# A change to a kernel

A Trainium2 kernel in raw Bass. Each change is traced through the code before it is run; then its result is given, and at the end why.

## The inputs

From the reference program:

~~~python
kernel_name = 'mk_seq_preln_d1_jaxref_r4_864439'
_drawn_inputs = setup_inputs
def setup_inputs(seed: int=0):
    np.random.seed(seed)
    _w = jnp.asarray
    def _L0_attn_setup():
        import jax, jax.numpy as jnp
        import numpy as np
        EPS = 1e-08
        def elu_feature_map(x):
            return jax.nn.elu(x) + 1.0
        key = jax.random.key(seed)
        ks = jax.random.split(key, 5)
        B, S, D = (2, 1024, 256)
        scale = 1.0 / np.sqrt(D).astype(np.float32)
        x = jax.random.normal(ks[0], (B, S, D), dtype=jnp.float32)
        Wq = jax.random.normal(ks[1], (D, D), dtype=jnp.float32) * scale
        Wk = jax.random.normal(ks[2], (D, D), dtype=jnp.float32) * scale
        Wv = jax.random.normal(ks[3], (D, D), dtype=jnp.float32) * scale
        Wo = jax.random.normal(ks[4], (D, D), dtype=jnp.float32) * scale
        return {'x': x, 'Wq': Wq, 'Wk': Wk, 'Wv': Wv, 'Wo': Wo}
    _L0_attn_in = _L0_attn_setup()
    def _L0_ffn_setup():
        import jax, jax.numpy as jnp
        import numpy as np
        E, H, I = (8, 256, 128)
        NG, TKG, TOPK = (4, 2, 4)
        SCALE = 2.5
        def _mlp(x, wg, wu, wd):
            return jax.nn.silu(x @ wg) * (x @ wu) @ wd
        key = jax.random.key(seed)
        ks = jax.random.split(key, 8)
        s = 0.02
        return {'hidden_states': jax.random.normal(ks[0], (32, 64, H), jnp.float32), 'gate_w': jax.random.normal(ks[1], (E, H), jnp.float32) * np.float32(np.sqrt(2.0 / H)), 'correction_bias': jnp.zeros((E,), jnp.float32), 'Wg': jax.random.normal(ks[2], (E, H, I), jnp.float32) * s, 'Wu': jax.random.normal(ks[3], (E, H, I), jnp.float32) * s, 'Wd': jax.random.normal(ks[4], (E, I, H), jnp.float32) * s, 'Wg_s': jax.random.normal(ks[5], (H, I), jnp.float32) * s, 'Wu_s': jax.random.normal(ks[6], (H, I), jnp.float32) * s, 'Wd_s': jax.random.normal(ks[7], (I, H), jnp.float32) * s}
    _L0_ffn_in = _L0_ffn_setup()
    _d = {'L0_attn_x': _L0_attn_in['x'], 'L0_attn_Wq': _L0_attn_in['Wq'], 'L0_attn_Wk': _L0_attn_in['Wk'], 'L0_attn_Wv': _L0_attn_in['Wv'], 'L0_attn_Wo': _L0_attn_in['Wo'], 'L0_ffn_gate_w': _L0_ffn_in['gate_w'], 'L0_ffn_correction_bias': _L0_ffn_in['correction_bias'], 'L0_ffn_Wg': _L0_ffn_in['Wg'], 'L0_ffn_Wu': _L0_ffn_in['Wu'], 'L0_ffn_Wd': _L0_ffn_in['Wd'], 'L0_ffn_Wg_s': _L0_ffn_in['Wg_s'], 'L0_ffn_Wu_s': _L0_ffn_in['Wu_s'], 'L0_ffn_Wd_s': _L0_ffn_in['Wd_s']}
    _x0 = _d['L0_attn_x']
    _d['L0_attn_x'] = jax.random.normal(jax.random.fold_in(jax.random.key(seed), 1), (16, 512, 256), dtype=_x0.dtype)
    del _x0
    return _d
def setup_inputs(seed=0):
    import zlib
    import numpy as np
    out = dict(_drawn_inputs(seed))
    spreads = {'L0_ffn_correction_bias': (0.0, 0.8)}
    factors = {'L0_attn_Wq': 4.311,
     'L0_ffn_gate_w': 4.889,
     'L0_ffn_Wg': 3.602,
     'L0_ffn_Wu': 3.56,
     'L0_ffn_Wd': 3.563,
     'L0_ffn_Wg_s': 4.876,
     'L0_ffn_Wu_s': 4.775,
     'L0_ffn_Wd_s': 4.799}
    for name, (base, spread) in spreads.items():
        noise = np.random.default_rng([zlib.crc32(name.encode()), seed]).standard_normal(out[name].shape)
        drawn = base * np.exp(spread * noise) if base else spread * noise
        out[name] = jnp.asarray(drawn.astype(out[name].dtype))
    for name, factor in factors.items():
        out[name] = (out[name] * factor).astype(out[name].dtype)
    return out
~~~

## The kernel

This version passes the check below. Parts that the changes do not touch are left out, as marked.

~~~python
import concourse.bass as bass
from concourse import mybir
from contextlib import ExitStack
import numpy as np
B, S, D = 16, 512, 256
H, DH = 16, 16
E, FF = 8, 128
GROUPS, TOP_GROUPS, TOP_K = 4, 2, 4
ROUTE_SCALE = 2.5
LN_EPS, ATT_EPS, ROUTE_EPS = 1e-5, 1e-8, 1e-20
P = 128
SUBS = S // P
RG = P // SUBS
KC = D // P
MH = P // DH
PAIRS = H // 2
PER_G = E // GROUPS
SLOTS = E + 1
HALF = SUBS // 2
ET, HR, CW, SM, XB = 3, 3, 4, 8, 3
BANKS = 6
WARM = 16
BEGIN, END = 3, B
STEP = {
# ... lines 25 to 56 left out
FIRST = {
# ... lines 58 to 65 left out
        up.3.0 k_turn.1.2
        """,
    "ACT": """
        piece.0.0 piece.1.0 turn.1.0 turn.0.0 piece.3.0 piece.2.0 k.0.0 q.0.0 k.1.0 piece.4.0 q_split.0.0
        v.1.0 q.1.0 mask.1.0 piece.5.0 v.0.0 mask.3.0 ln1_apply.0.1 k_turn.0.0 mask.5.0 mask.7.0 k_turn.1.0
        turn.0.1 turn.1.1 wide.0.0 q_split.1.0 piece.7.0 mask.9.0 mask.11.0 mask.15.0 mask.13.0 wide.1.0
        k.0.1 q.0.1 piece.6.0 q_split.0.1 at.0.0 piece.8.0 mask.1.1 at.1.0 mask.3.1 q.1.1 k.1.1 wide.0.1
        mask.5.1 k_turn.1.1 v.1.1 mask.7.1 k_turn.0.1 v.0.1 q_split.1.1 mask.11.1 turn.2.0 mask.9.1 turn.3.0
        piece.9.0 ln1_apply.0.2 mask.15.1 gate.0.0 mask.13.1 gate.1.0 turn.0.2 turn.1.2 route.0.0 gate.2.0
        k.0.2 q.0.2 wide.1.1 q_split.0.2 split.0.0 k_split.0.2 k.1.2 v.1.2 k_turn.0.2 at.0.1 at.1.1 v.0.2
        k_split.1.2 q.1.2 split.1.0 split.2.0 gate.3.0 gate.4.0 gate.5.0 k_turn.1.2 split.4.0 split.5.0
        split.3.0 wide.1.2 q_split.1.2
        """,
    "POOL": """
        rstd1.0.0 piece.1.0 piece.2.0 rstd1.0.1 piece.3.0 piece.4.0 mask.1.0 piece.5.0 qk.0.0 mask.3.0
        mask.7.0 mask.5.0 qk.1.0 piece.7.0 mask.11.0 mask.9.0 mask.15.0 mask.13.0 at.0.0 qk.0.1 at.1.0
        mask.3.1 mask.1.1 piece.8.0 mask.5.1 rstd2.0.0 mask.7.1 qk.1.1 rstd1.0.2 piece.9.0 mask.15.1
        mask.9.1 mask.13.1 mask.11.1 k_split.0.2 split.0.0 piece.6.0 weigh.1.0 qk.0.2 split.1.0 weigh.2.0
        qk.1.2 at.1.1 split.2.0 at.0.1 weigh.4.0 weigh.5.0 weigh.3.0 rstd2.0.1
        """,
    "DVE": """
# ... lines 87 to 95 left out
        ln2_apply.0.1 blocks.1.1 mask.7.2 mask.6.2 ln1_stats.0.3 gate.8.0 q_split.1.2 gate.7.0
        """,
    "SP": """
        load_x.0.0 consts.0.0 piece.0.0 piece.1.0 piece.3.0 piece.2.0 load_x.0.1 piece.5.0 piece.9.0
        piece.4.0 piece.6.0 load_x.0.2 piece.7.0 small.0.0 piece.8.0 cw_store.0.0 cw_load.0.0 cw_load.1.0
        cw_load.2.0 cw_load.4.0 load_x.0.3 cw_load.3.0
        """,
}
LAST = {
# ... lines 105 to 147 left out
BANK = {
# ... lines 149 to 158 left out
BANKED = ("turn", "v", "k", "q", "k_turn", "state", "scores", "o", "wo", "router", "gate", "up")
def entries(text):
    return [(name, int(i), int(n)) for name, i, n in (entry.split(".") for entry in text.split())]
def program(engine):
    step = entries(STEP[engine])
    middle = [(name, i, t - lag) for t in range(BEGIN, END) for name, i, lag in step if 0 <= t - lag < B]
    return entries(FIRST[engine]) + middle + entries(LAST[engine])
def slot_weights(i, b):
    return (i + 1) % SLOTS if b == B - 1 else i
def fills(name, i):
    if name == "scores":
        return [("scores", 4 * i + g) for g in range(4)]
    if name == "values":
        return [("o", i // 2)] if i % 2 == 0 else []
    return [(name, i)] if name in BANKED else []
def nth(engine, names, per=1):
    count, table = 0, {}
    for name, i, b in program(engine):
        if name in names:
            count += per
            table[name, i, b] = count
    return table
def nth_of(engine, name, i, per=1):
    batches = [b for other, j, b in program(engine) if (other, j) == (name, i)]
    return {b: per * (n + 1) for n, b in enumerate(batches)}
def fill_counts():
    count, table = 0, {}
    for name, i, b in program("PE"):
        if name == "scores":
            for g in range(4):
                count += 1
                table["scores", 4 * i + g, b] = count
        elif name in BANKED or name in ("values", "inter"):
            count += 1
            table[name, i, b] = count
    return table
def bank_uses():
    count, table = [0] * BANKS, {}
    for name, i, b in program("PE"):
        for use in fills(name, i):
            count[BANK[use]] += 1
            table[use + (b,)] = count[BANK[use]]
    return table
FILLED, USES = fill_counts(), bank_uses()
TURNED = [{b for name, j, b in program("PE") if (name, j) == part} for part in (("turn", 0), ("turn", 2), ("k_turn", 0))]
def linear_attention_moe(nc, x, w_qkvo, w_gate_up, w_down, w_router, bias, consts, out):
    f32, f32r = mybir.dt.float32, mybir.dt.float32r
    ALU, ACT, AX = mybir.AluOpType, mybir.ActivationFunctionType, mybir.AxisListType
    ctx = ExitStack()
    with ctx:
        def sb(name, shape, dt=f32):
            return ctx.enter_context(nc.sbuf_tensor(name, shape, dt))
        def ps(name, shape):
            return ctx.enter_context(nc.psum_tensor(name, shape, f32))
        def sem(name):
            return ctx.enter_context(nc.semaphore(name))
        wa_hi, wa_lo = (sb(f"wa_{n}", [P, KC, 4 * D], f32r) for n in ("hi", "lo"))
        wg_hi, wg_lo = (sb(f"wg_{n}", [P, SLOTS, 2, KC, FF], f32r) for n in ("hi", "lo"))
        wd_hi, wd_lo = (sb(f"wd_{n}", [P, SLOTS, D], f32r) for n in ("hi", "lo"))
        wr = sb("wr", [P, KC, RG])
        bias_sb = sb("bias_sb", [P, E])
        cst = sb("cst", [P, CONST_COLS])
# ... lines 221 to 228 left out
        x_mid = [sb(f"x_mid{i}", [P, SUBS, D]) for i in range(2)]
        xa_hi, xa_lo = (sb(f"xa_{n}", [P, KC, S], f32r) for n in ("hi", "lo"))
        at_hi, at_lo = (sb(f"at_{n}", [P, KC, S], f32r) for n in ("hi", "lo"))
        num_t = sb("num_t", [P, KC, S])
        norm2 = num_t[:, :, :].rearrange("p k (a d) -> p (k a) d", d=D)
        xt_hi, xt_lo = ([sb(f"xt_{n}{i}", [P, KC, S], f32r) for i in range(2)] for n in ("hi", "lo"))
# ... lines 235 to 238 left out
        k_hi, k_lo = (sb(f"k_{n}", [P, KC, S], f32r) for n in ("hi", "lo"))
        q_hi, q_lo = (sb(f"q_{n}", [P, 2, S], f32r) for n in ("hi", "lo"))
# ... lines 241 to 251 left out
        minus_mean, veps1, rstd1, shift1 = (sb(n, [P, SUBS]) for n in ("minus_mean", "veps1", "rstd1", "shift1"))
        veps2, rstd2 = (sb(n, [P, SUBS]) for n in ("veps2", "rstd2"))
        compare = sb("compare", [P, S // DH, DH + 1])
        def compared(n):
            return compare[:, 0:SUBS * n, 0:2 * n].rearrange("p (s a) (t b) -> p s a t b", s=SUBS, t=2)
# ... lines 257 to 266 left out
        cw_all = sb("cw_all", [P, CW, S])
        et = sb("et", [P, ET, S])
        h_hi, h_lo = (sb(f"h_{n}", [P, HR, S], f32r) for n in ("hi", "lo"))
        bank = [ps(f"bank{i}", [P, S]) for i in range(BANKS)]
        y_bank = [ps(f"y_bank{i}", [P, 2, D]) for i in range(2)]
        cw_dram = nc.dram_tensor("cw_dram", [2, E, S], f32, kind="Internal").ap()
        x_dram = [nc.dram_tensor(f"x{i}_dram", [2, SUBS * D, P], f32, kind="Internal").ap() for i in (1, 2)]
        k_dram = nc.dram_tensor("k_dram", [2, KC * (SUBS - 1) * P, P], f32, kind="Internal").ap()
        x_v = x.rearrange("b (s p) d -> b p s d", p=P)
        out_v = out.rearrange("b (s p) d -> b p s d", p=P)
        cst_in, small_in, zeros_set = sem("cst_in"), sem("small_in"), sem("zeros_set")
        split_hi, SPLIT_HI = sem("split_hi"), nth("ACT", ("piece",))
        attn_split, SPLIT_DVE = sem("attn_split"), nth("DVE", ("piece",))
        split_lo, SPLIT_POOL = sem("split_lo"), nth("POOL", ("piece",))
        x_half = sem("x_half")
        x_loaded = [sem(f"x_loaded{i}") for i in range(XB)]
        out_sent = [sem(f"out_sent{i}") for i in range(2)]
        cw_stored = sem("cw_stored")
        cw_loaded = [sem(f"cw_loaded{i}") for i in range(CW)]
        cw_last = [sem(f"cw_last{i}") for i in range(E - CW)]
        filled = sem("filled")
        drained = [sem(f"drained{i}") for i in range(BANKS)]
        down_done, half_done = sem("down_done"), sem("half_done")
        DOWN = nth("PE", ("down",))
        shift_ready, SHIFT = sem("shift_ready"), nth("POOL", ("rstd1",))
        rstd1_ready = sem("rstd1_ready")
# ... lines 293 to 301 left out
        EXPO = nth("ACT", ("k", "q"))
# ... lines 303 to 306 left out
        UNSPLIT = min(b for _, _, b in K_HI)
# ... lines 308 to 322 left out
        y_drained, Y_DRAINED = sem("y_drained"), nth("DVE", ("result",), 2)
# ... lines 324 to 329 left out
        GOT = [nth_of("SP", "get", i, 16) for i in range(3)]
# ... lines 331 to 333 left out
        def wait_for(eng, s, value):
            if value > shown.get((id(eng), id(s)), 0):
                eng.wait_ge(s, value)
                shown[id(eng), id(s)] = value
        def wait(eng, s, table, name, i, b):
            if b >= 0:
                wait_for(eng, s, table[name, i, b])
        def wait_filled(eng, name, i, b):
            wait(eng, filled, FILLED, name, i, b)
        def wait_drained(eng, name, i, b):
            if b >= 0:
                wait_for(eng, drained[BANK[name, i]], USES[name, i, b])
        def wait_free(eng, use, b):
            n = USES[use + (b,)] - 1
            if n > 0:
                wait_for(eng, drained[BANK[use]], n)
        def wait_blocks(eng, i, b):
            n = BLOCKED["blocks", i, b] - 1
            if n > 0:
                wait_for(eng, put_done, 64 * n)
            else:
                for j in range(4):
                    wait_filled(eng, "scores", j, UNSPLIT - 1)
        def wait_weighed(eng, i, b):
            if ("weigh", i, b) in WEIGHED:
                wait_for(eng, weighed, WEIGHED["weigh", i, b])
            else:
                wait_for(eng, weighed_dve, WEIGHED_DVE["weigh", i, b])
        def wait_h_lo(eng, i, b):
            if ("split", i, b) in H_LO:
                wait_for(eng, h_lo_done, H_LO["split", i, b])
            else:
                wait_for(eng, h_lo_dve, H_LO_DVE["split", i, b])
        def cw_extra(k):
            return scores[:, k - CW, :, :].rearrange("p a q -> p (a q)")
        def cw_buffer(eng, i, b):
            k = slot_weights(i, b) - 1
            if b == B - 1 and k >= CW:
                wait_for(eng, cw_last[k - CW], 16)
                return cw_extra(k)
            n = E * b + k
            wait_for(eng, cw_loaded[n % CW], 16 * (n // CW + 1))
            return cw_all[:, n % CW, :]
        def wait_at(eng, i, b):
            if b < 0:
                return
            if ("at", i, b) in AT_LO:
                wait_for(eng, at_lo_done, AT_LO["at", i, b])
            else:
                wait_for(eng, at_lo_pool, AT_POOL["at", i, b])
        def wait_normal(eng, which, b):
            for i in (2 * which, 2 * which + 1):
                if b in TURNED[which]:
                    wait_drained(eng, "turn", i, b)
                else:
                    wait_for(eng, taken_lo, TAKEN_LO["take", i, b])
        def slot(b, e, n):
            return divmod(SLOTS * b + e - n, SLOTS)
        GU = 2 * KC * FF
        staging = ([cw_all[:, 2 * j:2 * j + 2, :].rearrange("p a n -> p (a n)") for j in range(2)]
                   + [scores[:, 2 * j:2 * j + 2, :, :].rearrange("p a h n -> p (a h n)") for j in range(4)]
                   + [x_mid[1 - j][:, :, :].rearrange("p s d -> p (s d)") for j in range(2)])
        PIECES = [(w_qkvo[:, kc], 4 * D, wa_hi[:, kc], wa_lo[:, kc]) for kc in range(KC)]
        for s in range(0, SLOTS, 2):
            n = min(2, SLOTS - s)
            PIECES.append((w_gate_up[:, s * GU:(s + n) * GU], n * GU,
# ... lines 400 to 403 left out
            PIECES.append((w_down[:, s * D:(s + n) * D], n * D,
                           wd_hi[:, s:s + n].rearrange("p s n -> p (s n)"),
                           wd_lo[:, s:s + n].rearrange("p s n -> p (s n)")))
        NP, NS = len(PIECES), len(staging)
        staged = [sem(f"staged{n}") for n in range(NP)]
        GATE_PIECE = [KC + i // 2 for i in range(SLOTS)]
        DOWN_PIECE = [KC + (SLOTS + 1) // 2 + i // 4 for i in range(SLOTS)]
        def wait_split(eng, n):
            if ("piece", n, 0) in SPLIT_DVE:
                wait_for(eng, attn_split, SPLIT_DVE["piece", n, 0])
            else:
                wait_for(eng, split_lo, SPLIT_POOL["piece", n, 0])
        block = ctx.enter_context(nc.Block())
        @block.sync
        def _(sp):
            def load_x(b):
                wait_drained(sp, "wo", 0, b - XB)
                wait_drained(sp, "wo", 1, b - XB)
                if b == 0:
                    sp.dma_start(x_in[0][:, 0:HALF, :], x_v[0][:, 0:HALF, :]).then_inc(x_half, 16)
                    sp.dma_start(x_in[0][:, HALF:SUBS, :], x_v[0][:, HALF:SUBS, :]).then_inc(x_loaded[0], 16)
                else:
                    sp.dma_start(x_in[b % XB][:, :, :], x_v[b]).then_inc(x_loaded[b % XB], 16)
            for name, i, b in program("SP"):
                if name == "load_x":
                    load_x(b)
                elif name == "consts":
                    sp.dma_start(cst[:, :], consts).then_inc(cst_in, 16)
                elif name == "small":
                    sp.dma_start(bias_sb[:, :], bias.partition_broadcast(P)).then_inc(small_in, 16)
                    sp.dma_start(wr[:, :, :], w_router).then_inc(small_in, 16)
                elif name == "piece":
                    if i >= NS:
                        wait_split(sp, i - NS)
                    src, cols, _, _ = PIECES[i]
                    sp.dma_start(staging[i % NS][:, 0:cols], src).then_inc(staged[i], 16)
                elif name == "cw_store":
                    sp.wait_ge(cw_turned, b + 1)
                    for g in range(SUBS):
                        sp.dma_start(cw_dram[b % 2][:, g * P:(g + 1) * P], cw_t[RG * g:RG * g + E, :])\
                            .then_inc(cw_stored, 16)
                elif name == "cw_load":
                    sp.wait_ge(cw_stored, 64 * b + 64)
                    if b == 0:
                        for n in range(NS, NP):
                            wait_split(sp, n)
                    if b == B - 1 and i >= CW:
                        for j in range(SUBS):
# ... lines 452 to 467 left out
                elif name == "get":
                    sp.wait_ge(put_done, PUT["put", i, b])
                    if i == 2:
                        wait_filled(sp, "state", 0, b - 1)
                        wait_filled(sp, "state", 1, b - 1)
                        sp.dma_start(k_tok[:, :, :, :].rearrange("p m c d -> p (m c) d"),
                                     k_dram[b % 2].rearrange("(n p) d -> p n d", p=P)).then_inc(got[2], 16)
                    else:
                        sp.dma_start(landed[i].rearrange("p s k n -> p (s k) n"),
                                     x_dram[i][b % 2].rearrange("(n p) d -> p n d", p=P)).then_inc(got[i], 16)
                elif name == "store":
                    for j in range(2):
                        half = slice(j * HALF, (j + 1) * HALF)
                        sp.wait_ge(y_drained, Y_DRAINED["result", 0, b] - 1 + j)
                        sp.dma_start(out_v[b][:, half, :], x_mid[b % 2][:, half, :]).then_inc(out_sent[b % 2], 16)
            sp.wait_ge(out_sent[0], 32 * (B // 2))
            sp.wait_ge(out_sent[1], 32 * (B // 2))
        @block.scalar
        def _(act):
            def weights_high(n):
                _, cols, hi, _ = PIECES[n]
                act.wait_ge(staged[n], 16)
                nc.scalar.activation(hi, staging[n % NS][:, 0:cols], ACT.Copy).then_inc(split_hi, 1)
            act.wait_ge(zeros_set, 1)
            nc.scalar.activation(warm[:, :], power, ACT.Tanh)
            for name, i, b in program("ACT"):
                if name == "piece":
                    weights_high(i)
                elif name == "ln1_apply":
                    act.wait_ge(shift_ready, SHIFT["rstd1", 0, b])
                    wait_drained(act, "k", 1, b - 1)
                    wait_drained(act, "q", 1, b - 1)
# ... lines 500 to 560 left out
                elif name == "k_split":
                    act.wait_ge(drained[BANK["k", i]], USES["k", i, b])
                    wait_filled(act, "scores", 8 * i + 3, b - 1)
                    wait_filled(act, "scores", 8 * i + 7, b - 1)
                    nc.scalar.activation(k_hi[:, i, :], kf[:, i, :], ACT.Copy).then_inc(k_hi_done, 1)
                elif name == "k_turn":
                    act.wait_ge(filled, FILLED["k_turn", i, b])
                    wait_filled(act, "state", i, b - 1)
                    nc.scalar.activation(k_tok[:, i, :, :].rearrange("p c d -> p (c d)"),
                                         bank[BANK["k_turn", i]][:, 0:(SUBS - 1) * P], ACT.Copy)\
                        .then_inc(drained[BANK["k_turn", i]], 1)
                elif name == "mask":
                    if b == 0:
                        wait_split(act, KC + (i % SM) // 2)
                    act.wait_ge(filled, FILLED["scores", i, b])
                    wait_filled(act, "values", (i // 4 - 2) % 4, b if i >= 8 else b - 1)
                    nc.scalar.activation(scores[:, i % SM, :, :].rearrange("p h q -> p (h q)"),
# ... lines 578 to 610 left out
        def _(pool):
            nc.gpsimd.memset(power, -0.5).then_inc(zeros_set, 1)
            nc.gpsimd.memset(v_win[:, :, :, 1, :], 0.0).then_inc(zeros_set, 1)
            nc.gpsimd.memset(cw[:, :, :], 0.0).then_inc(zeros_set, 1)
            pool.wait_ge(zeros_set, 1)
            for name, i, b in program("POOL"):
                if name == "piece":
                    pool.wait_ge(split_hi, SPLIT_HI["piece", i, 0])
                    _, cols, hi, lo = PIECES[i]
                    nc.gpsimd.tensor_tensor(lo, staging[i % NS][:, 0:cols], hi.bitcast(f32), ALU.subtract)\
                        .then_inc(split_lo, 1)
                elif name == "rstd1":
                    pool.wait_ge(var1_ready, VAR1["ln1_stats", 0, b])
                    wait(pool, norm1_ready, NORM1, "ln1_apply", 0, b - 1)
                    nc.gpsimd.tensor_tensor(rstd1[:, :], veps1[:, :], power, ALU.pow).then_inc(rstd1_ready, 1)
                    pool.wait_ge(rstd1_ready, b + 1)
                    nc.gpsimd.tensor_tensor(shift1[:, :], minus_mean[:, :], rstd1[:, :], ALU.mult)\
                        .then_inc(shift_ready, 1)
                elif name == "take":
                    pool.wait_ge(taken_hi, TAKEN_HI["take", i, b])
                    dst, hi = (xa_lo, xa_hi) if i < 2 else (xt_lo[b % 2], xt_hi[b % 2])
                    nc.gpsimd.tensor_tensor(dst[:, i % 2, :].rearrange("p (s n) -> p s n", n=P),
                                            landed[i // 2][:, :, i % 2, :],
                                            hi[:, i % 2, :].bitcast(f32).rearrange("p (s n) -> p s n", n=P),
                                            ALU.subtract).then_inc(taken_lo, 1)
                elif name == "k_split":
                    pool.wait_ge(k_hi_done, K_HI["k_split", i, b])
                    nc.gpsimd.tensor_tensor(k_lo[:, i, :], kf[:, i, :], k_hi[:, i, :].bitcast(f32), ALU.subtract)\
                        .then_inc(k_lo_done, 1)
                elif name == "rstd2":
                    pool.wait_ge(var2_ready, VAR2["ln2_stats", 0, b])
                    wait(pool, norm2_ready, NORM2, "ln2_apply", 0, b - 1)
                    nc.gpsimd.tensor_tensor(rstd2[:, :], veps2[:, :], power, ALU.pow).then_inc(rstd2_ready, 1)
                elif name == "qk":
                    pool.wait_ge(cum_done, CUM["cum", i, b])
                    pool.wait_ge(drained[BANK["q", i]], USES["q", i, b])
                    nc.gpsimd.tensor_tensor(cum[:, i, :], cum[:, i, :], qf[:, i, :], ALU.mult).then_inc(qk_done, 1)
                elif name == "mask":
                    pool.wait_ge(drained[BANK["scores", i]], USES["scores", i, b])
                    nc.gpsimd.tensor_tensor(scores[:, i % SM, :, :], scores[:, i % SM, :, :],
                                            causal.unsqueeze(1).broadcast_to([P, 4, P]), ALU.mult).then_inc(masked, 1)
                elif name == "at":
                    pool.wait_ge(at_hi_done, AT_HI["at", i, b])
                    nc.gpsimd.tensor_tensor(at_lo[:, i, :], num_t[:, i, :], at_hi[:, i, :].bitcast(f32), ALU.subtract)\
                        .then_inc(at_lo_pool, 1)
                elif name == "weigh":
                    weights = cw_buffer(pool, i, b)
                    pool.wait_ge(drained[BANK["up", i]], USES["up", i, b])
                    nc.gpsimd.tensor_tensor(et[:, i % ET, :], et[:, i % ET, :], weights, ALU.mult).then_inc(weighed, 1)
                elif name == "split":
                    pool.wait_ge(h_hi_done, H_HI["split", i, b])
                    nc.gpsimd.tensor_tensor(h_lo[:, i % HR, :], et[:, i % ET, :], h_hi[:, i % HR, :].bitcast(f32),
                                            ALU.subtract).then_inc(h_lo_done, 1)
        @block.vector
        def _(dve):
            pair = sig_c[:, :, :].rearrange("p s (g t) -> p s g t", t=PER_G)
            own = [0]
            def link(ins):
                own[0] += 1
                ins.then_inc(chain, 1)
                dve.wait_ge(chain, own[0])
            def layernorm_stats(src, mv, veps, ready, loaded=None, value=0):
                for s in range(SUBS):
                    if loaded is not None and s == HALF:
                        dve.wait_ge(loaded, value)
                    last = nc.vector.bn_stats(stats[:, s, :], src[:, s, :])
                link(last)
                for j in range(SUBS):
                    last = nc.vector.bn_aggr(mv[:, j, :], stats[:, j, :])
                link(last)
                nc.vector.tensor_scalar(veps[:, :], mv[:, :, 1], LN_EPS, None, ALU.add).then_inc(ready, 1)
            def beaten(values, n, cmp, before, rank):
                other = values.unsqueeze(2).broadcast_to([P, SUBS, n, n])
                own_v = values.unsqueeze(3).broadcast_to([P, SUBS, n, n])
                nc.vector.tensor_tensor(cmp[:, :, :, 0, :], other, own_v, ALU.is_gt)
                link(nc.vector.tensor_tensor(cmp[:, :, :, 1, :], other, own_v, ALU.is_equal))
                link(nc.vector.tensor_tensor(cmp[:, :, :, 1, :], cmp[:, :, :, 1, :],
                                             before.unsqueeze(1).broadcast_to([P, SUBS, n, n]), ALU.mult))
                link(nc.vector.tensor_reduce(rank[:, :, :], cmp[:, :, :, :, :].rearrange("p s a t b -> p (s a) (t b)"),
                                             AX.X, ALU.add))
            link(nc.vector.memset(compare[:, :, DH:DH + 1], ATT_EPS))
            for name, i, b in program("DVE"):
# ... lines 693 to 707 left out
                elif name == "ln1_apply":
                    dve.wait_ge(shift_ready, SHIFT["rstd1", 0, b])
                    for s in range(SUBS):
                        last = nc.vector.tensor_scalar(norm1[:, s, :], x_in[b % XB][:, s, :], rstd1[:, s:s + 1],
                                                       shift1[:, s:s + 1], ALU.mult, ALU.add)
                    last.then_inc(norm1_ready, 1)
                    dve.wait_ge(cst_in, 16)
                elif name == "turn":
                    dve.wait_ge(turn_hi, TURN_HI["turn", i, b])
                    dst, hi = (xa_lo, xa_hi) if i < 2 else (xt_lo[b % 2], xt_hi[b % 2])
                    nc.vector.tensor_tensor(dst[:, i % 2, :], bank[BANK["turn", i]][:, :],
                                            hi[:, i % 2, :].bitcast(f32), ALU.subtract)\
                        .then_inc(drained[BANK["turn", i]], 1)
                elif name in ("k", "q"):
                    dve.wait_ge(exp_done, EXPO[name, i, b])
# ... lines 723 to 761 left out
                        last = nc.vector.transpose(blocks[:, j * n:(j + 1) * n], src[:, j, 0:n])
                    last.then_inc(blocked, 1)
                elif name == "state":
                    dve.wait_ge(filled, FILLED["state", i, b])
                    wait_filled(dve, "inter", 2 * i, b - 1)
                    wait_filled(dve, "inter", 2 * i + 1, b - 1)
                    nc.vector.tensor_tensor(st[:, i, :, :].rearrange("p c (g n) -> p c g n", g=4),
# ... lines 769 to 778 left out
                    nc.vector.tensor_tensor(st[:, i, 2, :], st[:, i, 1, :], st[:, i, 2, :], ALU.add)\
                        .then_inc(state_done, 1)
                elif name == "cum":
                    dve.wait_ge(drained[BANK["k", i]], USES["k", i, b])
                    wait(dve, rden_spread, SPREAD, "spread", i, b - 1)
                    nc.vector.tensor_tensor_scan(cum[:, i, :], one.broadcast_to([P, S]), kf[:, i, :], 0.0,
                                                 ALU.mult, ALU.add).then_inc(cum_done, 1)
                elif name == "mask":
                    if b == 0:
                        wait_split(dve, KC + (i % SM) // 2)
                    dve.wait_ge(filled, FILLED["scores", i, b])
                    wait_filled(dve, "values", (i // 4 - 2) % 4, b if i >= 8 else b - 1)
                    nc.vector.tensor_tensor(scores[:, i % SM, :, :],
# ... lines 792 to 794 left out
                elif name == "den":
                    dve.wait_ge(qk_done, QK["qk", i, b])
                    wait(dve, rden_wide, WIDE, "wide", i, b - 1)
                    link(nc.vector.transpose(block_t, cum[:, i, :].rearrange("p (a d) -> p a d", d=DH)))
                    link(nc.vector.tensor_reduce(den[:, :], compare[:, :, :], AX.X, ALU.add))
# ... lines 800 to 900 left out
                elif name == "split":
                    dve.wait_ge(h_hi_done, H_HI["split", i, b])
                    nc.vector.tensor_tensor(h_lo[:, i % HR, :], et[:, i % ET, :], h_hi[:, i % HR, :].bitcast(f32),
                                            ALU.subtract).then_inc(h_lo_dve, 1)
                elif name == "result":
                    for j in range(2):
                        if j == 0:
                            dve.wait_ge(half_done, b + 1)
                        else:
                            dve.wait_ge(down_done, DOWN["down", SLOTS - 1, b])
                        xm = x_mid[b % 2][:, 2 * j:2 * j + 2, :]
                        nc.vector.tensor_tensor(xm, xm, y_bank[j][:, :, :], ALU.add).then_inc(y_drained, 1)
        @block.tensor
        def _(pe):
            def product(dst, lhs, rhs, first, last, shared=False):
                (lh, ll), (rh, rl) = lhs, rhs
                for n, (l, r) in enumerate(((lh, rh), (lh, rl), (ll, rh))):
                    ins = nc.tensor.matmul(dst, l, r, start=first and n == 0, stop=last and n == 2,
                                           skip_group_check=shared)
                return ins
            def cols(parts, *index):
                return tuple(p[index] for p in parts)
            WA, WG, WD = (wa_hi, wa_lo), (wg_hi, wg_lo), (wd_hi, wd_lo)
            XA, AT = (xa_hi, xa_lo), (at_hi, at_lo)
            ALL = slice(None)
            pe.wait_ge(cst_in, 16)
            for n in range(WARM):
                nc.tensor.transpose(bank[BANK["turn", 0]][:, 0:P], ident, ident)
            for name, i, b in program("PE"):
                XT = (xt_hi[b % 2], xt_lo[b % 2])
# ... lines 931 to 942 left out
                elif name == "down":
                    wait_h_lo(pe, i, b)
                    if i == 0:
                        wait(pe, y_drained, Y_DRAINED, "result", 0, b - 1)
                    if b == 0:
                        wait_split(pe, DOWN_PIECE[i])
                    for s in range(SUBS):
                        last = product(y_bank[s // 2][:, s % 2, :],
                                       (h_hi[:, i % HR, s * P:(s + 1) * P], h_lo[:, i % HR, s * P:(s + 1) * P]),
                                       cols(WD, ALL, slot_weights(i, b), ALL), i == 0 and s % 2 == 0, i == SLOTS - 1, shared=True)
                        if i == SLOTS - 1 and s == HALF - 1:
                            last.then_inc(half_done, 1)
                    last.then_inc(down_done, 1)
                elif name == "warm":
                    for _ in range(i):
                        nc.tensor.transpose(y_bank[0][:, 0, 0:P], ident, ident)
                elif name == "turn":
                    norm = norm1 if i < 2 else norm2
                    if i < 2:
                        pe.wait_ge(norm1_ready, NORM1["ln1_apply", 0, b])
                    else:
                        pe.wait_ge(norm2_ready, NORM2["ln2_apply", 0, b])
# ... lines 965 to 968 left out
                elif name in ("v", "wo"):
# ... lines 970 to 972 left out
                        wait_at(pe, 0, b)
                        wait_at(pe, 1, b)
                    if b == 0:
                        for n in range(KC):
                            wait_split(pe, n)
                    src = XA if name == "v" else AT
                    w0 = 2 * D if name == "v" else 3 * D
# ... lines 980 to 1081 left out
C_IDENT = 0
C_CAUSAL = C_IDENT + P
C_BLOCK = C_CAUSAL + P
C_EO = C_BLOCK + P
C_TIE_E = C_EO + 2
C_TIE_G = C_TIE_E + E * E
C_ONE = C_TIE_G + GROUPS * GROUPS
CONST_COLS = C_ONE + 1
def constants():
    c = np.zeros((P, CONST_COLS), np.float32)
    p = np.arange(P)
    c[:, C_IDENT:C_IDENT + P] = np.eye(P)
    c[:, C_CAUSAL:C_CAUSAL + P] = p[None, :] >= p[:, None]
    c[:, C_BLOCK:C_BLOCK + P] = (p[:, None] // DH) == (p[None, :] // DH)
    c[:, C_EO] = (p // DH) % 2 == 0
    c[:, C_EO + 1] = (p // DH) % 2 == 1
    for at, n in ((C_TIE_E, E), (C_TIE_G, GROUPS)):
        c[:, at:at + n * n] = (np.arange(n)[None, :] < np.arange(n)[:, None]).reshape(-1)
    c[:, C_ONE] = 1.0
    return c
def kernel(**inputs):
# ... lines 1103 to 1106 left out
    gate = np.concatenate([g["ffn_Wg_s"][None], g["ffn_Wg"]])
    up = np.concatenate([g["ffn_Wu_s"][None], g["ffn_Wu"]])
    down = np.concatenate([g["ffn_Wd_s"][None], g["ffn_Wd"]])
# ... lines 1110 to 1121 left out
    for name, v in arrays.items():
        v = np.ascontiguousarray(v)
        ins[f"in_{name}"] = v
        args.append(nc.dram_tensor(f"in_{name}", v.shape, mybir.dt.from_np(v.dtype), kind="ExternalInput").ap())
    args.append(nc.dram_tensor("out_y", (B, S, D), mybir.dt.float32, kind="ExternalOutput").ap())
# ... lines 1127 to 1130 left out
~~~

## The check

Each version is built for the chip and then run in the instruction-level simulator with its race detector on. The run must end, and the outputs must be finite and agree with the reference within bounds. A version can fail by a data race, a semaphore race, a deadlock, NaN or inf, wrong values, a read of memory that it has not written, or a refusal by the build. The simulator fills memory that was never written with NaN and refuses most reads of bytes that still belong to an earlier tile. The race detector takes semaphore waits and drains, with what follows from them, as order. Queue order serves between TensorE's matmuls and transposes, except in the row-tile case below; on another engine it does not order a compute instruction's write after an earlier compute instruction's read, whatever the distance. It also counts as data races, when nothing orders them, two engines on one PSUM bank and 32-partition quadrant, reads included; two matmuls from different row tiles of one tiling mode into one bank and quadrant; and two Pool instructions in which different Q7 cores both read or both write the same 16 partitions, the cores being counted from each operand's start partition. A wait on an engine's compute instruction covers its earlier compute instructions. Most reads of SBUF or PSUM bytes last written under another tensor's name are refused, padding included.

## Change 1, to the kernel above

~~~diff
--- before.py
+++ after.py
@@ -66,21 +66,21 @@
         up.3.0 k_turn.1.2
         """,
     "ACT": """
-        piece.0.0 piece.1.0 turn.1.0 turn.0.0 piece.3.0 piece.2.0 k.0.0 q.0.0 k.1.0 piece.4.0 q_split.0.0
-        v.1.0 q.1.0 mask.1.0 piece.5.0 v.0.0 mask.3.0 ln1_apply.0.1 k_turn.0.0 mask.5.0 mask.7.0 k_turn.1.0
-        turn.0.1 turn.1.1 wide.0.0 q_split.1.0 piece.7.0 mask.9.0 mask.11.0 mask.15.0 mask.13.0 wide.1.0
-        k.0.1 q.0.1 piece.6.0 q_split.0.1 at.0.0 piece.8.0 mask.1.1 at.1.0 mask.3.1 q.1.1 k.1.1 wide.0.1
+        piece.0.0 piece.1.0 piece.2.0 piece.3.0 turn.1.0 turn.0.0 piece.5.0 piece.4.0 k.0.0 q.0.0 k.1.0 piece.6.0 q_split.0.0
+        v.1.0 q.1.0 mask.1.0 piece.7.0 v.0.0 mask.3.0 ln1_apply.0.1 k_turn.0.0 mask.5.0 mask.7.0 k_turn.1.0
+        turn.0.1 turn.1.1 wide.0.0 q_split.1.0 piece.9.0 mask.9.0 mask.11.0 mask.15.0 mask.13.0 wide.1.0
+        k.0.1 q.0.1 piece.8.0 q_split.0.1 at.0.0 piece.10.0 mask.1.1 at.1.0 mask.3.1 q.1.1 k.1.1 wide.0.1
         mask.5.1 k_turn.1.1 v.1.1 mask.7.1 k_turn.0.1 v.0.1 q_split.1.1 mask.11.1 turn.2.0 mask.9.1 turn.3.0
-        piece.9.0 ln1_apply.0.2 mask.15.1 gate.0.0 mask.13.1 gate.1.0 turn.0.2 turn.1.2 route.0.0 gate.2.0
+        piece.11.0 ln1_apply.0.2 mask.15.1 gate.0.0 mask.13.1 gate.1.0 turn.0.2 turn.1.2 route.0.0 gate.2.0
         k.0.2 q.0.2 wide.1.1 q_split.0.2 split.0.0 k_split.0.2 k.1.2 v.1.2 k_turn.0.2 at.0.1 at.1.1 v.0.2
         k_split.1.2 q.1.2 split.1.0 split.2.0 gate.3.0 gate.4.0 gate.5.0 k_turn.1.2 split.4.0 split.5.0
         split.3.0 wide.1.2 q_split.1.2
         """,
     "POOL": """
-        rstd1.0.0 piece.1.0 piece.2.0 rstd1.0.1 piece.3.0 piece.4.0 mask.1.0 piece.5.0 qk.0.0 mask.3.0
-        mask.7.0 mask.5.0 qk.1.0 piece.7.0 mask.11.0 mask.9.0 mask.15.0 mask.13.0 at.0.0 qk.0.1 at.1.0
-        mask.3.1 mask.1.1 piece.8.0 mask.5.1 rstd2.0.0 mask.7.1 qk.1.1 rstd1.0.2 piece.9.0 mask.15.1
-        mask.9.1 mask.13.1 mask.11.1 k_split.0.2 split.0.0 piece.6.0 weigh.1.0 qk.0.2 split.1.0 weigh.2.0
+        rstd1.0.0 piece.1.0 piece.2.0 piece.3.0 piece.4.0 rstd1.0.1 piece.5.0 piece.6.0 mask.1.0 piece.7.0 qk.0.0 mask.3.0
+        mask.7.0 mask.5.0 qk.1.0 piece.9.0 mask.11.0 mask.9.0 mask.15.0 mask.13.0 at.0.0 qk.0.1 at.1.0
+        mask.3.1 mask.1.1 piece.10.0 mask.5.1 rstd2.0.0 mask.7.1 qk.1.1 rstd1.0.2 piece.11.0 mask.15.1
+        mask.9.1 mask.13.1 mask.11.1 k_split.0.2 split.0.0 piece.8.0 weigh.1.0 qk.0.2 split.1.0 weigh.2.0
         qk.1.2 at.1.1 split.2.0 at.0.1 weigh.4.0 weigh.5.0 weigh.3.0 rstd2.0.1
         """,
     "DVE": """
@@ -96,8 +96,8 @@
         ln2_apply.0.1 blocks.1.1 mask.7.2 mask.6.2 ln1_stats.0.3 gate.8.0 q_split.1.2 gate.7.0
         """,
     "SP": """
-        load_x.0.0 consts.0.0 piece.0.0 piece.1.0 piece.3.0 piece.2.0 load_x.0.1 piece.5.0 piece.9.0
-        piece.4.0 piece.6.0 load_x.0.2 piece.7.0 small.0.0 piece.8.0 cw_store.0.0 cw_load.0.0 cw_load.1.0
+        load_x.0.0 consts.0.0 piece.0.0 piece.1.0 piece.2.0 piece.3.0 consts.1.0 piece.5.0 piece.4.0 load_x.0.1 piece.7.0 piece.11.0
+        piece.6.0 piece.8.0 load_x.0.2 piece.9.0 small.0.0 piece.10.0 cw_store.0.0 cw_load.0.0 cw_load.1.0
         cw_load.2.0 cw_load.4.0 load_x.0.3 cw_load.3.0
         """,
 }
@@ -274,7 +274,7 @@
         k_dram = nc.dram_tensor("k_dram", [2, KC * (SUBS - 1) * P, P], f32, kind="Internal").ap()
         x_v = x.rearrange("b (s p) d -> b p s d", p=P)
         out_v = out.rearrange("b (s p) d -> b p s d", p=P)
-        cst_in, small_in, zeros_set = sem("cst_in"), sem("small_in"), sem("zeros_set")
+        ident_in, cst_in, small_in, zeros_set = sem("ident_in"), sem("cst_in"), sem("small_in"), sem("zeros_set")
         split_hi, SPLIT_HI = sem("split_hi"), nth("ACT", ("piece",))
         attn_split, SPLIT_DVE = sem("attn_split"), nth("DVE", ("piece",))
         split_lo, SPLIT_POOL = sem("split_lo"), nth("POOL", ("piece",))
@@ -286,7 +286,7 @@
         cw_last = [sem(f"cw_last{i}") for i in range(E - CW)]
         filled = sem("filled")
         drained = [sem(f"drained{i}") for i in range(BANKS)]
-        down_done, half_done = sem("down_done"), sem("half_done")
+        down_done, half_done, quarter_done = sem("down_done"), sem("half_done"), sem("quarter_done")
         DOWN = nth("PE", ("down",))
         shift_ready, SHIFT = sem("shift_ready"), nth("POOL", ("rstd1",))
         rstd1_ready = sem("rstd1_ready")
@@ -390,10 +390,13 @@
         def slot(b, e, n):
             return divmod(SLOTS * b + e - n, SLOTS)
         GU = 2 * KC * FF
-        staging = ([cw_all[:, 2 * j:2 * j + 2, :].rearrange("p a n -> p (a n)") for j in range(2)]
+        NA = 2 * KC
+        staging = ([cw_all[:, j, :] for j in range(NA)]
                    + [scores[:, 2 * j:2 * j + 2, :, :].rearrange("p a h n -> p (a h n)") for j in range(4)]
-                   + [x_mid[1 - j][:, :, :].rearrange("p s d -> p (s d)") for j in range(2)])
-        PIECES = [(w_qkvo[:, kc], 4 * D, wa_hi[:, kc], wa_lo[:, kc]) for kc in range(KC)]
+                   + [x_mid[1 - j][:, :, :].rearrange("p s d -> p (s d)") for j in range(2)]
+                   + [cw_all[:, 0:2, :].rearrange("p a n -> p (a n)"), cw_all[:, 2, :]])
+        PIECES = [(w_qkvo[:, kc, cs], 2 * D, wa_hi[:, kc, cs], wa_lo[:, kc, cs])
+                  for cs in (slice(0, 2 * D), slice(2 * D, 4 * D)) for kc in range(KC)]
         for s in range(0, SLOTS, 2):
             n = min(2, SLOTS - s)
             PIECES.append((w_gate_up[:, s * GU:(s + n) * GU], n * GU,
@@ -404,10 +407,10 @@
             PIECES.append((w_down[:, s * D:(s + n) * D], n * D,
                            wd_hi[:, s:s + n].rearrange("p s n -> p (s n)"),
                            wd_lo[:, s:s + n].rearrange("p s n -> p (s n)")))
-        NP, NS = len(PIECES), len(staging)
+        NP, NS = len(PIECES), len(staging) - 2
         staged = [sem(f"staged{n}") for n in range(NP)]
-        GATE_PIECE = [KC + i // 2 for i in range(SLOTS)]
-        DOWN_PIECE = [KC + (SLOTS + 1) // 2 + i // 4 for i in range(SLOTS)]
+        GATE_PIECE = [NA + i // 2 for i in range(SLOTS)]
+        DOWN_PIECE = [NA + (SLOTS + 1) // 2 + i // 4 for i in range(SLOTS)]
         def wait_split(eng, n):
             if ("piece", n, 0) in SPLIT_DVE:
                 wait_for(eng, attn_split, SPLIT_DVE["piece", n, 0])
@@ -428,15 +431,21 @@
                 if name == "load_x":
                     load_x(b)
                 elif name == "consts":
-                    sp.dma_start(cst[:, :], consts).then_inc(cst_in, 16)
+                    if i == 0:
+                        sp.dma_start(cst[:, 0:C_CAUSAL], consts[:, 0:C_CAUSAL]).then_inc(ident_in, 16)
+                    else:
+                        sp.dma_start(cst[:, C_CAUSAL:], consts[:, C_CAUSAL:]).then_inc(cst_in, 16)
                 elif name == "small":
                     sp.dma_start(bias_sb[:, :], bias.partition_broadcast(P)).then_inc(small_in, 16)
                     sp.dma_start(wr[:, :, :], w_router).then_inc(small_in, 16)
                 elif name == "piece":
-                    if i >= NS:
-                        wait_split(sp, i - NS)
+                    if i == NS:
+                        wait_split(sp, 0)
+                        wait_split(sp, 1)
+                    elif i > NS:
+                        wait_split(sp, 2)
                     src, cols, _, _ = PIECES[i]
-                    sp.dma_start(staging[i % NS][:, 0:cols], src).then_inc(staged[i], 16)
+                    sp.dma_start(staging[i][:, 0:cols], src).then_inc(staged[i], 16)
                 elif name == "cw_store":
                     sp.wait_ge(cw_turned, b + 1)
                     for g in range(SUBS):
@@ -475,19 +484,23 @@
                     else:
                         sp.dma_start(landed[i].rearrange("p s k n -> p (s k) n"),
                                      x_dram[i][b % 2].rearrange("(n p) d -> p n d", p=P)).then_inc(got[i], 16)
+                elif name == "store" and b == B - 1:
+                    for j in range(SUBS):
+                        sp.wait_ge(y_drained, Y_DRAINED["result", 0, b] - 1 + j)
+                        sp.dma_start(out_v[b][:, j, :], x_mid[b % 2][:, j, :]).then_inc(out_sent[b % 2], 16)
                 elif name == "store":
                     for j in range(2):
                         half = slice(j * HALF, (j + 1) * HALF)
                         sp.wait_ge(y_drained, Y_DRAINED["result", 0, b] - 1 + j)
                         sp.dma_start(out_v[b][:, half, :], x_mid[b % 2][:, half, :]).then_inc(out_sent[b % 2], 16)
             sp.wait_ge(out_sent[0], 32 * (B // 2))
-            sp.wait_ge(out_sent[1], 32 * (B // 2))
+            sp.wait_ge(out_sent[1], 32 * (B // 2) + 32)
         @block.scalar
         def _(act):
             def weights_high(n):
                 _, cols, hi, _ = PIECES[n]
                 act.wait_ge(staged[n], 16)
-                nc.scalar.activation(hi, staging[n % NS][:, 0:cols], ACT.Copy).then_inc(split_hi, 1)
+                nc.scalar.activation(hi, staging[n][:, 0:cols], ACT.Copy).then_inc(split_hi, 1)
             act.wait_ge(zeros_set, 1)
             nc.scalar.activation(warm[:, :], power, ACT.Tanh)
             for name, i, b in program("ACT"):
@@ -571,7 +584,7 @@
                         .then_inc(drained[BANK["k_turn", i]], 1)
                 elif name == "mask":
                     if b == 0:
-                        wait_split(act, KC + (i % SM) // 2)
+                        wait_split(act, NA + (i % SM) // 2)
                     act.wait_ge(filled, FILLED["scores", i, b])
                     wait_filled(act, "values", (i // 4 - 2) % 4, b if i >= 8 else b - 1)
                     nc.scalar.activation(scores[:, i % SM, :, :].rearrange("p h q -> p (h q)"),
@@ -617,7 +630,7 @@
                 if name == "piece":
                     pool.wait_ge(split_hi, SPLIT_HI["piece", i, 0])
                     _, cols, hi, lo = PIECES[i]
-                    nc.gpsimd.tensor_tensor(lo, staging[i % NS][:, 0:cols], hi.bitcast(f32), ALU.subtract)\
+                    nc.gpsimd.tensor_tensor(lo, staging[i][:, 0:cols], hi.bitcast(f32), ALU.subtract)\
                         .then_inc(split_lo, 1)
                 elif name == "rstd1":
                     pool.wait_ge(var1_ready, VAR1["ln1_stats", 0, b])
@@ -679,6 +692,16 @@
                     last = nc.vector.bn_aggr(mv[:, j, :], stats[:, j, :])
                 link(last)
                 nc.vector.tensor_scalar(veps[:, :], mv[:, :, 1], LN_EPS, None, ALU.add).then_inc(ready, 1)
+            def last_result(b):
+                for s in range(SUBS):
+                    if s == HALF - 1:
+                        dve.wait_ge(half_done, b + 1)
+                    elif s == SUBS - 1:
+                        dve.wait_ge(down_done, DOWN["down", SLOTS - 1, b])
+                    else:
+                        dve.wait_ge(quarter_done, s // 2 + 1)
+                    xm = x_mid[b % 2][:, s, :]
+                    nc.vector.tensor_tensor(xm, xm, y_bank[s // 2][:, s % 2, :], ALU.add).then_inc(y_drained, 1)
             def beaten(values, n, cmp, before, rank):
                 other = values.unsqueeze(2).broadcast_to([P, SUBS, n, n])
                 own_v = values.unsqueeze(3).broadcast_to([P, SUBS, n, n])
@@ -711,7 +734,6 @@
                         last = nc.vector.tensor_scalar(norm1[:, s, :], x_in[b % XB][:, s, :], rstd1[:, s:s + 1],
                                                        shift1[:, s:s + 1], ALU.mult, ALU.add)
                     last.then_inc(norm1_ready, 1)
-                    dve.wait_ge(cst_in, 16)
                 elif name == "turn":
                     dve.wait_ge(turn_hi, TURN_HI["turn", i, b])
                     dst, hi = (xa_lo, xa_hi) if i < 2 else (xt_lo[b % 2], xt_hi[b % 2])
@@ -762,6 +784,7 @@
                         last = nc.vector.transpose(blocks[:, j * n:(j + 1) * n], src[:, j, 0:n])
                     last.then_inc(blocked, 1)
                 elif name == "state":
+                    wait_for(dve, cst_in, 16)
                     dve.wait_ge(filled, FILLED["state", i, b])
                     wait_filled(dve, "inter", 2 * i, b - 1)
                     wait_filled(dve, "inter", 2 * i + 1, b - 1)
@@ -779,13 +802,15 @@
                     nc.vector.tensor_tensor(st[:, i, 2, :], st[:, i, 1, :], st[:, i, 2, :], ALU.add)\
                         .then_inc(state_done, 1)
                 elif name == "cum":
+                    wait_for(dve, cst_in, 16)
                     dve.wait_ge(drained[BANK["k", i]], USES["k", i, b])
                     wait(dve, rden_spread, SPREAD, "spread", i, b - 1)
                     nc.vector.tensor_tensor_scan(cum[:, i, :], one.broadcast_to([P, S]), kf[:, i, :], 0.0,
                                                  ALU.mult, ALU.add).then_inc(cum_done, 1)
                 elif name == "mask":
-                    if b == 0:
-                        wait_split(dve, KC + (i % SM) // 2)
+                    wait_for(dve, cst_in, 16)
+                    if b == 0:
+                        wait_split(dve, NA + (i % SM) // 2)
                     dve.wait_ge(filled, FILLED["scores", i, b])
                     wait_filled(dve, "values", (i // 4 - 2) % 4, b if i >= 8 else b - 1)
                     nc.vector.tensor_tensor(scores[:, i % SM, :, :],
@@ -902,6 +927,8 @@
                     dve.wait_ge(h_hi_done, H_HI["split", i, b])
                     nc.vector.tensor_tensor(h_lo[:, i % HR, :], et[:, i % ET, :], h_hi[:, i % HR, :].bitcast(f32),
                                             ALU.subtract).then_inc(h_lo_dve, 1)
+                elif name == "result" and b == B - 1:
+                    last_result(b)
                 elif name == "result":
                     for j in range(2):
                         if j == 0:
@@ -923,7 +950,7 @@
             WA, WG, WD = (wa_hi, wa_lo), (wg_hi, wg_lo), (wd_hi, wd_lo)
             XA, AT = (xa_hi, xa_lo), (at_hi, at_lo)
             ALL = slice(None)
-            pe.wait_ge(cst_in, 16)
+            pe.wait_ge(ident_in, 16)
             for n in range(WARM):
                 nc.tensor.transpose(bank[BANK["turn", 0]][:, 0:P], ident, ident)
             for name, i, b in program("PE"):
@@ -952,6 +979,8 @@
                                        cols(WD, ALL, slot_weights(i, b), ALL), i == 0 and s % 2 == 0, i == SLOTS - 1, shared=True)
                         if i == SLOTS - 1 and s == HALF - 1:
                             last.then_inc(half_done, 1)
+                        elif i == SLOTS - 1 and b == B - 1 and s < SUBS - 1:
+                            last.then_inc(quarter_done, 1)
                     last.then_inc(down_done, 1)
                 elif name == "warm":
                     for _ in range(i):
@@ -973,7 +1002,7 @@
                         wait_at(pe, 0, b)
                         wait_at(pe, 1, b)
                     if b == 0:
-                        for n in range(KC):
+                        for n in range(KC, NA):
                             wait_split(pe, n)
                     src = XA if name == "v" else AT
                     w0 = 2 * D if name == "v" else 3 * D
~~~

### Trace

1. Hunks in order.
- ACT, POOL, SP lists: pieces renumbered (old n≥2 becomes n+2), new pieces 2, 3 inserted, `consts.1.0` added.
- New semaphores `ident_in`, `quarter_done`.
- `staging`: four rows of `cw_all`, four `scores` pairs, two `x_mid`, then `cw_all[:, 0:2]` and `cw_all[:, 2]`. Attention weights become four pieces of 2·D columns. `NA` = 4.
- `NS = len(staging) - 2`; `GATE_PIECE`, `DOWN_PIECE` offset by `NA`.
- SP: `cst` loaded in two DMAs; new reuse waits; `staging[i]`.
- SP: last batch stored in four quarters; final `out_sent[1]` wait raised by 32.
- ACT and Pool read `staging[n]`; ACT mask waits on piece `NA + (i % SM) // 2`.
- DVE: `last_result` reads `y_bank[s // 2][:, s % 2, :]`; the `cst_in` wait moves to `state`, `cum`, `mask`.
- PE: start waits on `ident_in`; `quarter_done` incremented in the last `down`; `v`/`wo` wait on pieces 2, 3.

2. Counts. SLOTS = 9 gives 5 gate pieces. `DOWN_PIECE` uses `i // 4`, so 3 down pieces with 4, 4 and 1 slots. NP = 4 + 5 + 3 = 12, indices 0 to 11, as in the lists. `staging` has 4 + 4 + 2 + 2 = 12 entries, so NS = 10. Gate pieces 4 to 7 need 2·GU = 1024 columns and sit in `scores` pairs of 2·4·128 = 1024. Piece 8 (512) is in `x_mid[1]`, piece 9 (1024) in `x_mid[0]`, piece 10 (1024) in `cw_all[:, 0:2]`, piece 11 (256) in `cw_all[:, 2]`. Pieces 0 to 3 take 512 each, one row of S = 512. Every piece fits its buffer.

3. Staging reuse. Does piece 10 or 11 overwrite a row still being read? Piece 10 covers rows 0 and 1, and `i == NS` waits `wait_split(sp, 0)` and `wait_split(sp, 1)`. Piece 11 covers row 2 and waits `wait_split(sp, 2)`. The low split follows the high copy (`pool.wait_ge(split_hi, ...)`), so both readers are covered. The first `cw_load` waits for pieces 10 and 11 only. Row 3 holds piece 3: `split_lo` counts Pool pieces in order, and pieces 10 and 11 come after piece 3 in the Pool list, so that wait covers it. Piece 0 is absent from the Pool list; the DVE list and its piece handler are left out.

4. Could the new orders deadlock? SP issues 0, 1, 2, 3, consts.1, 5, 4, load_x.1, 7, then piece 11 waits for Pool piece 2. Pool reaches it after `rstd1.0.0` and piece 1, needing ACT pieces 1 and 2, whose DMAs are issued. Pool piece 4 needs ACT's count at `piece.4.0`, after `turn.1.0`, `turn.0.0`, `piece.5.0`. Those turns need `norm1` of batch 0, which needs only `rstd1.0.0`, first on Pool. `rstd1.0.1` now sits behind piece 4, as it sat behind the same weights (old piece 2) before. Masks of batch 0 wait on pieces 4 to 7, the old 2 to 5 renumbered. No cycle appears in the printed lists; the PE and DVE lists are left out.

5. Constants. `ident` lies in columns 0 to 127, which `ident_in` covers, and the PE warm-up reads only `ident`. Pool reads `causal` in `mask.1.0` with no `cst_in` wait of its own, after ACT's mask drain. Earlier the order came through `pe.wait_ge(cst_in, 16)`. Now it can come through another `cst_in` wait ahead of ACT's mask drain. Whether one stands there depends on the DVE list and the `q_split` handler, which are left out. This stays a possible race, not shown. Weight waits for the `k` and `q` matmuls are left out as well; pieces 0 and 1 hold columns 0 to 511, and `v`/`wo` at `w0` = 512, 768 match pieces 2 and 3.

6. Semaphore values at the end, b = 15. `Y_DRAINED["result", 0, 15]` = 32 with `per` 2, so batches 0 to 14 leave 30. SP waits for 31, 32, 33, 34; `last_result` increments four times to 34. `out_sent[1]`: seven odd batches give 7·32 = 224, batch 15 gives 4·16 = 64, total 288 = 32·8 + 32. `out_sent[0]` stays 256. In `down` with i = 8: s = 0 increments `quarter_done` to 1, s = 1 `half_done` to 16, s = 2 `quarter_done` to 2, s = 3 `down_done`. DVE waits: s = 0 for 1, s = 1 for 16, s = 2 for 2, s = 3 for `down_done`. Each instruction carries one increment and every wait is met, each by a single engine in order.

7. PSUM layout. `y_bank[i]` is `[P, 2, D]` fp32: 2·256·4 = 2048 bytes per partition. The Trainium skill, "PSUM — Partial Sum Buffer", gives a bank as 2 KiB. With six `bank` tensors of 2048 bytes the eight banks are all used, so `y_bank[0][:, 0, :]` and `y_bank[0][:, 1, :]` share one bank on all four quadrants.

8. Is DVE's first read ordered against PE's next writes to that bank? PE, i = 8, b = 15: s = 0 runs three matmuls into `y_bank[0][:, 0, :]`, the last with `then_inc(quarter_done, 1)`. s = 1 follows at once with three matmuls into `y_bank[0][:, 1, :]`; the loop `for s in range(SUBS)` has no wait inside. DVE at s = 0 waits only `dve.wait_ge(quarter_done, 1)` and reads `y_bank[0][:, 0, :]`. That wait covers PE up to s = 0. `half_done` is waited on only at s = 1, after the read. PE's one wait on `y_drained` is at `i == 0` for batch b − 1. Earlier DVE work (`split` through `h_lo`) feeds PE before the loop and cannot follow s = 1's completion by any printed wait. So a DVE read and PE writes meet one bank and quadrant with no order. The same page says disjoint columns of a bank still collide and that guards go by bank and quadrant; the detector counts this as a data race. The pair repeats at s = 2: DVE reads `y_bank[1][:, 0, :]` after `quarter_done` = 2 while s = 3 writes `y_bank[1][:, 1, :]`. The old `result` read bank 0 only after `half_done` and bank 1 only after `down_done`.

9. Stores. The DMA of `x_mid[1][:, j, :]` waits for the j-th add, and later adds write other quarters. These are ordered, and the operands (SBUF plus one PSUM input on DVE) are legal.

10. Weighing. Counts, shapes and semaphore totals hold, and no deadlock shows. The bank conflict of step 8 lacks any ordering on every schedule and is met in batch 15. The `causal` read of step 5 is only possible, would come earlier, and is of the same class. The forecast is a data race, on `y_bank[0]` between `last_result` at s = 0 and the s = 1 matmuls.

Verdict before the run: it fails with a data race (chance of passing: 4 in 100).

### Result

The version failed with a data race.

~~~text
PsumBankConflict: PSUM bank conflict (core 0): DVE READ(y_bank0) and the earlier PE WRITE(y_bank0) both use PSUM bank 6, partitions 0-31, and nothing orders them: the earlier instruction is PE instruction #8039 and engine DVE is only synchronized with PE instructions through #8036.
Prior Instruction I-17615 :  PE Matmult out=[dt.float32@y_bank0_set+256:[[512, 128], [1, 256]]] in=[dt.float32r@wd_hi_set:[[2304, 128], [1, 256]], dt.float32r@h_lo_set+1152:[[1536, 128], [1, 128]]] start_tensor_calc=False stop_tensor_calc=True tile_size=(128, 128) tile_position=(0, 0)  update:S[half_done]++1
Current Instruction I-7913 : DVE TensorTensor wait:S[quarter_done]>=1 out=[dt.float32@x_mid1_set:[[1024, 128], [1, 256]]] in=[dt.float32@x_mid1_set:[[1024, 128], [1, 256]], dt.float32@y_bank0_set:[[512, 128], [1, 256]]] op=AluOpType.add  update:S[y_drained]++1
~~~

## Trying a fix

Step 8 found it. DVE I-7913 is `last_result` at s = 0, waiting on `quarter_done` >= 1, which covers PE only to #8036; PE I-17615 (#8039, `half_done`, column 256) is the third matmul of s = 1 in that bank. DVE's first read of each bank must wait for both halves.

~~~diff
--- before.py
+++ after.py
@@ -287,5 +287,5 @@
         filled = sem("filled")
         drained = [sem(f"drained{i}") for i in range(BANKS)]
-        down_done, half_done, quarter_done = sem("down_done"), sem("half_done"), sem("quarter_done")
+        down_done, half_done = sem("down_done"), sem("half_done")
         DOWN = nth("PE", ("down",))
         shift_ready, SHIFT = sem("shift_ready"), nth("POOL", ("rstd1",))
@@ -695,10 +695,8 @@
             def last_result(b):
                 for s in range(SUBS):
-                    if s == HALF - 1:
+                    if s == 0:
                         dve.wait_ge(half_done, b + 1)
-                    elif s == SUBS - 1:
+                    elif s == HALF:
                         dve.wait_ge(down_done, DOWN["down", SLOTS - 1, b])
-                    else:
-                        dve.wait_ge(quarter_done, s // 2 + 1)
                     xm = x_mid[b % 2][:, s, :]
                     nc.vector.tensor_tensor(xm, xm, y_bank[s // 2][:, s % 2, :], ALU.add).then_inc(y_drained, 1)
@@ -980,6 +978,4 @@
                         if i == SLOTS - 1 and s == HALF - 1:
                             last.then_inc(half_done, 1)
-                        elif i == SLOTS - 1 and b == B - 1 and s < SUBS - 1:
-                            last.then_inc(quarter_done, 1)
                     last.then_inc(down_done, 1)
                 elif name == "warm":
~~~

`half_done` = 16 follows PE's last write to `y_bank[0]`, and `down_done` its last to `y_bank[1]`, so all four reads are ordered; s = 1 and s = 3 inherit the waits. `y_drained` still reaches 34 and `out_sent[1]` 288, so the quarter stores stand. No new wait cycle arises. What remains is the open `causal` read of step 5, though the run reached batch 15 without reporting it. Chance of passing: 90 in 100.

The patched version passed the check.

The run confirms the patch in the simulator; it was not run on a chip. It cures the fault: DVE first reads each `y_bank` after PE's last matmul there. It gives up the overlap of the s = 0 and s = 2 adds with the matmuls of s = 1 and s = 3, and with it `quarter_done`; the four quarter stores stay. The second conflict, on `y_bank[1]`, was never reported, so no run tested its hunk alone.

## Why change 1 failed

The rule comes from the Trainium skill, "PSUM — Partial Sum Buffer": two engines must not use one bank and quadrant at once, even at disjoint columns. Before the change `result` read each bank only after `half_done` or `down_done`, the signals of PE's last matmul into it. By that page a chip is harmed when the accesses overlap, which is likely here: a collision error, status 1004, and wrong values read (not run).

The trace in hindsight. Steps 7 and 8 hold and decided it. The second conflict of step 8, on `y_bank[1]` at s = 2 against s = 3, was not reported (not run to that point); the patched version removes it with the `down_done` wait. The `causal` read doubted in step 5 stands unchanged in the patched version, so the detector finds it ordered there, likely through lines left out. Steps 3, 4 and 5 rested partly on the left-out DVE and PE lists, step 2 on the left-out shape of `scores`, step 6 on sixteen `result` entries; the pass bears out their outcome in the simulator.

To carry over. When a PSUM drain is cut into finer pieces with earlier signals, compute which pieces share a 2 KiB bank and quadrant, and check that each read is ordered against every matmul into that bank and quadrant, not only those into its own columns. A read may wait for the last of them, as here, or the later matmuls may wait for the read.
